# Recurrence scans stay on VectorE while the output mixing and gating of the EMA branch move to GpSimd; hi-part copies of the sorted half jobs move to ScalarE

A Trainium2 kernel in raw Bass, reviewed for correctness before it was run.

## The reference

~~~python
import numpy as np
import jax
import jax.numpy as jnp
def _softmax(x, axis=-1):
    return jax.nn.softmax(x, axis=axis)
def _gelu(x):
    return jax.nn.gelu(x, approximate=True)
def _silu(x):
    return jax.nn.silu(x)
def _sigmoid(x):
    return jax.nn.sigmoid(x)
def _layernorm(x, axis=-1, eps=1e-05):
    m = jnp.mean(x, axis=axis, keepdims=True)
    v = jnp.var(x, axis=axis, keepdims=True)
    return (x - m) / jnp.sqrt(v + eps)
def _scatter_add(tgt, idx, src, axis=0):
    return tgt.at[idx].add(src)
def _segment_sum(src, seg, n):
    return jax.ops.segment_sum(src, seg, n)
kernel_name = 'mk_prb_d1_jaxref_r8_6bd542'
def setup_inputs(seed: int=0):
    np.random.seed(seed)
    _w = jnp.asarray
    def _L0_attn_setup():
        import jax, jax.numpy as jnp
        import numpy as np
        import math
        EMBED_DIM = 128
        NDIM = 2
        SCALE = math.sqrt(1.0 / NDIM)
        def _ema_kernel(delta, alpha, beta, gamma, length):
            p = jax.nn.sigmoid(delta)
            a = jax.nn.sigmoid(alpha)
            q = 1.0 - p * a
            t = jnp.arange(length, dtype=q.dtype)
            vander = t[None, None, :] * jnp.log(q)
            kernel = p * beta * jnp.exp(vander)
            return jnp.einsum('dnl,dn->dl', kernel, gamma * SCALE)
        key = jax.random.key(seed)
        ks = jax.random.split(key, 6)
        B, S, D, N = (4, 1024, EMBED_DIM, NDIM)
        x = jax.random.normal(ks[0], (B, S, D), dtype=jnp.float32)
        delta = 0.2 * jax.random.normal(ks[1], (D, N, 1), dtype=jnp.float32)
        alpha = 0.2 * jax.random.normal(ks[2], (D, N, 1), dtype=jnp.float32)
        val = jnp.where(jnp.arange(N) % 2 == 1, -1.0, 1.0).reshape(N, 1).astype(jnp.float32)
        beta = 0.02 * jax.random.normal(ks[3], (D, N, 1), dtype=jnp.float32) + val
        gamma = jax.random.normal(ks[4], (D, N), dtype=jnp.float32)
        omega = jax.random.normal(ks[5], (D,), dtype=jnp.float32)
        return {'x': x, 'delta': delta, 'alpha': alpha, 'beta': beta, 'gamma': gamma, 'omega': omega}
    _L0_attn_in = _L0_attn_setup()
    def _L0_ffn_setup():
        import jax, jax.numpy as jnp
        import numpy as np
        B, S, H, F, E, R, TOPK = (4, 256, 128, 512, 4, 4, 2)
        def _more_forward(x, Wg, bg, W1, b1, W2, b2):
            b, s, h = x.shape
            cur = x
            for r in range(R):
                flat = cur.reshape(-1, h)
                logits = flat @ Wg[r] + bg[r]
                vals, idx = jax.lax.top_k(logits, TOPK)
                w = jax.nn.softmax(vals, axis=-1)
                cw = jnp.sum(jax.nn.one_hot(idx, E, dtype=flat.dtype) * w[..., None], axis=1)
                hmid = jax.nn.gelu(jnp.einsum('nh,ehf->enf', flat, W1) + b1[:, None, :])
                y = jnp.einsum('enf,efh->enh', hmid, W2) + b2[:, None, :]
                out = jnp.einsum('ne,enh->nh', cw, y)
                cur = cur + out.reshape(b, s, h)
            return cur
        key = jax.random.key(seed)
        ks = jax.random.split(key, 8)
        scale = 0.02
        return {'x': jax.random.normal(ks[0], (B, S, H), dtype=jnp.float32), 'Wg': jax.random.normal(ks[1], (R, H, E), dtype=jnp.float32) * scale, 'bg': jnp.zeros((R, E), dtype=jnp.float32), 'W1': jax.random.normal(ks[2], (E, H, F), dtype=jnp.float32) * scale, 'b1': jnp.zeros((E, F), dtype=jnp.float32), 'W2': jax.random.normal(ks[3], (E, F, H), dtype=jnp.float32) * scale, 'b2': jnp.zeros((E, H), dtype=jnp.float32)}
    _L0_ffn_in = _L0_ffn_setup()
    _d = {'L0_attn_x': _L0_attn_in['x'], 'L0_attn_delta': _L0_attn_in['delta'], 'L0_attn_alpha': _L0_attn_in['alpha'], 'L0_attn_beta': _L0_attn_in['beta'], 'L0_attn_gamma': _L0_attn_in['gamma'], 'L0_attn_omega': _L0_attn_in['omega'], 'L0_ffn_Wg': _L0_ffn_in['Wg'], 'L0_ffn_bg': _L0_ffn_in['bg'], 'L0_ffn_W1': _L0_ffn_in['W1'], 'L0_ffn_b1': _L0_ffn_in['b1'], 'L0_ffn_W2': _L0_ffn_in['W2'], 'L0_ffn_b2': _L0_ffn_in['b2']}
    _x0 = _d['L0_attn_x']
    _d['L0_attn_x'] = jax.random.normal(jax.random.fold_in(jax.random.key(seed), 1), (8, 512, 128), dtype=_x0.dtype)
    del _x0
    return _d
def reference(L0_attn_x, L0_attn_delta, L0_attn_alpha, L0_attn_beta, L0_attn_gamma, L0_attn_omega, L0_ffn_Wg, L0_ffn_bg, L0_ffn_W1, L0_ffn_b1, L0_ffn_W2, L0_ffn_b2):
    def _L0_attn_ref(x, delta, alpha, beta, gamma, omega):
        import jax, jax.numpy as jnp
        import numpy as np
        import math
        EMBED_DIM = 128
        NDIM = 2
        SCALE = math.sqrt(1.0 / NDIM)
        def _ema_kernel(delta, alpha, beta, gamma, length):
            p = jax.nn.sigmoid(delta)
            a = jax.nn.sigmoid(alpha)
            q = 1.0 - p * a
            t = jnp.arange(length, dtype=q.dtype)
            vander = t[None, None, :] * jnp.log(q)
            kernel = p * beta * jnp.exp(vander)
            return jnp.einsum('dnl,dn->dl', kernel, gamma * SCALE)
        B, S, D = x.shape
        residual = x * omega
        xt = jnp.transpose(x, (0, 2, 1))
        k = _ema_kernel(delta, alpha, beta, gamma, S)
        n = 2 * S
        k_f = jnp.fft.rfft(k.astype(jnp.float32), n=n)
        x_f = jnp.fft.rfft(xt.astype(jnp.float32), n=n)
        out = jnp.fft.irfft(x_f * k_f, n=n)[..., :S]
        out = out.astype(x.dtype)
        return jax.nn.silu(jnp.transpose(out, (0, 2, 1)) + residual)
    def _L0_ffn_ref(x, Wg, bg, W1, b1, W2, b2):
        import jax, jax.numpy as jnp
        import numpy as np
        B, S, H, F, E, R, TOPK = (4, 256, 128, 512, 4, 4, 2)
        def _more_forward(x, Wg, bg, W1, b1, W2, b2):
            b, s, h = x.shape
            cur = x
            for r in range(R):
                flat = cur.reshape(-1, h)
                logits = flat @ Wg[r] + bg[r]
                vals, idx = jax.lax.top_k(logits, TOPK)
                w = jax.nn.softmax(vals, axis=-1)
                cw = jnp.sum(jax.nn.one_hot(idx, E, dtype=flat.dtype) * w[..., None], axis=1)
                hmid = jax.nn.gelu(jnp.einsum('nh,ehf->enf', flat, W1) + b1[:, None, :])
                y = jnp.einsum('enf,efh->enh', hmid, W2) + b2[:, None, :]
                out = jnp.einsum('ne,enh->nh', cw, y)
                cur = cur + out.reshape(b, s, h)
            return cur
        return _more_forward(x, Wg, bg, W1, b1, W2, b2)
    x = L0_attn_x
    xn = _layernorm(x, axis=-1)
    x = x + _L0_attn_ref(xn, L0_attn_delta, L0_attn_alpha, L0_attn_beta, L0_attn_gamma, L0_attn_omega) + _L0_ffn_ref(xn, L0_ffn_Wg, L0_ffn_bg, L0_ffn_W1, L0_ffn_b1, L0_ffn_W2, L0_ffn_b2)
    return x
_drawn_inputs = setup_inputs
def setup_inputs(seed=0):
    import zlib
    import numpy as np
    out = dict(_drawn_inputs(seed))
    spreads = {'L0_ffn_bg': (0.0, 0.1), 'L0_ffn_b1': (0.0, 0.336), 'L0_ffn_b2': (0.0, 0.1)}
    factors = {'L0_attn_delta': 3.118, 'L0_attn_alpha': 3.766, 'L0_attn_beta': 8.0}
    for name, (base, spread) in spreads.items():
        noise = np.random.default_rng([zlib.crc32(name.encode()), seed]).standard_normal(out[name].shape)
        drawn = base * np.exp(spread * noise) if base else spread * noise
        out[name] = jnp.asarray(drawn.astype(out[name].dtype))
    for name, factor in factors.items():
        out[name] = (out[name] * factor).astype(out[name].dtype)
    return out
~~~

## The kernel before

This version passed the check below.

Parts that the change does not touch are left out, as marked.

~~~python
from contextlib import ExitStack
from collections import namedtuple
import concourse.bass as bass
from concourse import mybir
F32 = mybir.dt.float32
F32R = mybir.dt.float32r
BF16 = mybir.dt.bfloat16
I32 = mybir.dt.int32
ALU = mybir.AluOpType
ACT = mybir.ActivationFunctionType
AX_X = mybir.AxisListType.X
P = 128
E = 4
R = 4
FC = 4
BLK = 512
HALF = 256
TILES = 4
GROUPS = 2
NB = 4
NT = NB * TILES
GT = NB * BLK
CLASSES = 6
EXTRAS = 5
LAG = 3
ZR = 4
YR = 2
WR = 3
GR = 4
TR = 4
RW = 133
ID_COL = 128
GATE_COL = 129
LN_EPS = 1e-05
RSQRT_MAGIC = 0x5F3759DF
NEWTON = 3
RSQRT_STEPS = 3 + 3 * NEWTON
EMA_STEPS = 7
CH = 256
ZERO_GATE = NB * E * BLK
PHASES = [(0, 0), (1, 0), (0, 1), (1, 1), (0, 2), (1, 2), (0, 3), (1, 3)]
PAIRS = [(0, 1), (0, 2), (0, 3), (1, 3), (2, 3), (1, 2)]
SORTED_JOBS = [("F", 0), ("F", 1), ("X", 0), ("X", 1), ("F", 2), ("X", 2), ("F", 3), ("X", 3), ("F", 4),
               ("X", 4), ("F", 5), ("F", 6), ("F", 7)]
Job = namedtuple("Job", "p g kind i b e n")
def job_list():
    jobs, first = [], []
    for p, (g, r) in enumerate(PHASES):
        first.append(len(jobs))
        if p == 0:
            jobs += [Job(p, g, "D", i, i // E, i % E, BLK) for i in range(NB * E)]
        else:
            jobs += [Job(p, g, kind, i, i // 2 if kind == "F" else None, None, BLK if kind == "F" else HALF)
                     for kind, i in SORTED_JOBS]
    return jobs, first
JOBS, FIRST = job_list()
DENSE = FIRST[1]
NJ = len(JOBS)
STEPS = FC * NJ
FINAL_PHASES = (6, 7)
def hi_on_dve(s):
    job, c = JOBS[s // FC], s % FC
    return c % 2 == 1 if job.kind == "X" else job.kind == "D" and c == 3 and s // FC % 2 == 1
def at(p, j, c):
    return FIRST[p] + j, c
def places():
    t = {("N", 0): (-1, 0), ("N", 1): (1, 1), ("N", 2): (1, 3), ("N", 3): (2, 1),
         ("N", 4): (4, 3), ("N", 5): (5, 1), ("N", 6): (5, 3), ("N", 7): (6, 1),
         ("P", 0, 0): (10, 1), ("P", 0, 1): (11, 1), ("P", 0, 2): (13, 1), ("P", 0, 3): at(1, 1, 0)}
    for b in range(NB):
        t["G", 0, b] = [(0, 1), (4, 1), (5, 2), (6, 0)][b]
    for b in range(NB):
        t["I", 1, b] = [(14, 0), (14, 1), (14, 3), (15, 1)][b]
    for p in range(1, 8):
        t["G", p, 0] = (15, 2) if p == 1 else at(p - 1, 11, 1)
        t["P", p, 0] = at(p, 11, 2)
        t["P", p, 1] = at(p, 11, 3)
        t["P", p, 2] = at(p, 12, 2)
        t["P", p, 3] = at(p + 1, 1, 0) if p < 7 else (NJ, 0)
        if p >= 2:
            for b in range(NB):
                t["I", p, b] = at(p - 1, *[(9, 2), (10, 0), (10, 2), (11, 0)][b])
    for c in range(16):
        p, k = 1 + c // 3, c % 3
        t["A", c] = at(p, *[(7, 1), (10, 1), (12, 0)][k])
    return dict(sorted(t.items(), key=lambda kv: kv[1]))
T_AT = places()
T_TURN = {name: n for n, name in enumerate(T_AT)}
def later(place, steps):
    s = place[0] * FC + place[1] + steps
    return s // FC, s % FC
S_AT = {}
for _name, _at in T_AT.items():
    if _name[0] in "NI" and _name != ("N", 0):
        S_AT[_name] = later(_at, 1)
    elif _name[0] == "P" and _name[1] not in FINAL_PHASES:
        S_AT[_name] = later(_at, 0)
S_AT = dict(sorted(S_AT.items(), key=lambda kv: kv[1]))
S_TURN = {("N", 0): 0} | {name: n + 1 for n, name in enumerate(S_AT)}
L_AT = {name: later(place, 4 if name[0] == "N" else 3) for name, place in S_AT.items() if name[0] in "NP"}
L_AT = dict(sorted(L_AT.items(), key=lambda kv: kv[1]))
L_TURN = {("N", 0): 0} | {name: n + 1 for n, name in enumerate(L_AT)}
Gate = namedtuple("Gate", "key g r b0 nb start")
GATES = [Gate(("N", 0), 0, 0, 0, 1, None), Gate(("N", 1), 0, 0, 1, 1, (2, 3)), Gate(("N", 2), 0, 0, 2, 2, (4, 0)),
         Gate(("N", 4), 1, 0, 0, 2, (7, 0)), Gate(("N", 6), 1, 0, 2, 2, (8, 0))]
for _p in range(6):
    _g, _r = PHASES[_p]
    GATES.append(Gate(("P", _p, 0), _g, _r + 1, 0, 2, (14, 2) if _p == 0 else at(_p, 12, 3)))
    GATES.append(Gate(("P", _p, 2), _g, _r + 1, 2, 2, at(_p + 1, 2, 1)))
G_TURN = {gate.key: n for n, gate in enumerate(GATES)}
def gate_of(name):
    for n, gate in enumerate(GATES):
        if gate.key[:-1] == name[:-1] and gate.key[-1] <= name[-1] < gate.key[-1] + gate.nb:
            return n
    raise KeyError(name)
RANK_AT = {p: (9, 2) if p == 1 else at(p - 1, 4, 0) for p in range(1, 8)}
LAST_GATE = {p: G_TURN["N", 6] if p == 1 else G_TURN["P", p - 2, 2] for p in range(1, 8)}
G_EVENTS = [name for name in T_AT if name[0] == "G"]
MISC = [((-1, 0), 1, "logits", ("N", 0)), ((-1, 1), 0, "gates", 0)]
# ... lines 120 to 123 left out
MISC = [(kind, key) for _, _, kind, key in sorted(MISC, key=lambda entry: entry[:2])]
def misc_before(kind, key, other):
    return sum(k == other for k, _ in MISC[:MISC.index((kind, key))])
EMA_AT = [[(4, 0), (4, 1), (4, 2), (4, 3), (6, 0), (6, 2)], [(6, 3), (8, 0), (8, 1), (8, 2), (8, 3), (10, 0)],
          [(10, 1), (10, 2), (10, 3), (11, 0), (11, 1), (11, 3)]]
EMA_TANH_AT = [(6, 1), (9, 0), (11, 2)]
TABLE_AT = [(7, 0), (7, 2), (8, 0), (9, 0)]
TABLE_STEPS = 19
GATE_STEPS = 10
CLASS_STEPS = 3
SCATTERS_A_STEP = 2
CT = {"hhi": (0, 8), "hlo": (8, 16), "mid": (16, 20), "number": (20, 25), "row": (25, 33), "pair": (33, 45),
      "holds": (45, 69), "extra": (69, 165), "one": (165, 197)}
def ema_and_routed_ffn_kernel(nc, x, delta, alpha, beta, gamma, omega, Wg, bg, W1, b1, W2, b2, out):
    B, T, H = x.shape
    F = W1.shape[2]
    N = delta.shape[1]
    EMA_SCALE = (1.0 / N) ** 0.5
    ROWS = E * FC + E + 1
# ... lines 143 to 146 left out
    with ExitStack() as ctx:
        def sb(name, shape, dt=F32):
            return ctx.enter_context(nc.sbuf_tensor(name, shape, dt))
        def ps(name, shape):
            return ctx.enter_context(nc.psum_tensor(name, shape, F32))
        def sem(name):
            return ctx.enter_context(nc.semaphore(name))
# ... lines 154 to 159 left out
        sorted_rows = [nc.dram_tensor(f"sorted_rows{g}", [GT, RW], F32, kind="Internal").ap() for g in range(GROUPS)]
        gate_rows = [nc.dram_tensor(f"gate_rows{g}", [ZERO_GATE + HALF], F32, kind="Internal").ap()
# ... lines 162 to 246 left out
        total_ps = misc[:, 352:352 + CLASSES]
        omega_col = cols[:, E * FC + E:ROWS]
        x_in = [sem(f"x_in{n}") for n in range(4)]
        w1_in = [sem(f"w1_in{e}") for e in range(E)]
# ... lines 251 to 277 left out
        ema_exp = sem("ema_exp")
        ema_chain = sem("ema_chain")
        q_ready = sem("q_ready")
        state_copied = sem("state_copied")
# ... lines 282 to 288 left out
        added = sem("added")
        spare_full = sem("spare_full")
        spare_free = sem("spare_free")
        cur_hi_ready = sem("cur_hi_ready")
        cur_ready = sem("cur_ready")
        logits_full = sem("logits_full")
        logits_taken = sem("logits_taken")
        gate_step = sem("gate_step")
        gap_done = sem("gap_done")
        gate_arg_done = sem("gate_arg_done")
        tanh_done = sem("tanh_done")
        gate_ready = sem("gate_ready")
        class_step = sem("class_step")
        member_ready = sem("member_ready")
        rank_full = sem("rank_full")
        rank_step = sem("rank_step")
        rank_taken = sem("rank_taken")
        position_ready = sem("position_ready")
        ident_ready = sem("ident_ready")
        table_step = sem("table_step")
        table_ready = sem("table_ready")
        ema_step = sem("ema_step")
        pre_tanh_done = sem("pre_tanh_done")
        def wait(eng, s, value):
            if value > 0:
                eng.wait_ge(s, value)
        def block_cols(b):
            return slice(b * BLK, (b + 1) * BLK)
        def tiles_of(b, nb=1):
            return slice(b * TILES, (b + nb) * TILES)
        def w1(job, c):
            w = w_all[:, job.e] if job.kind == "D" else w_job[:, slot(job)]
            return w[:, c * P:(c + 1) * P], w[:, F + c * P:F + (c + 1) * P]
        def w2(job, c):
            w = w_all[:, job.e] if job.kind == "D" else w_job[:, slot(job)]
            return w[:, 2 * F + c * P:2 * F + (c + 1) * P], w[:, 3 * F + c * P:3 * F + (c + 1) * P]
        def slot(job):
            return (FIRST[job.p] + turn_in_phase(job) - DENSE) % WR
        def turn_in_phase(job):
            return SORTED_JOBS.index((job.kind, job.i))
        def uses(j):
            return (j - DENSE) // WR + 1
        def hi_count(s, on_dve):
            return sum(hi_on_dve(n) == on_dve for n in range(s + 1))
        def block_done(p, b):
            return E * (b + 1) if p == 0 else FIRST[p] + (10, 10, 11, 13)[b]
        def where(name):
            if name[0] == "N":
                return name[1] // NB, name[1] % NB
            return PHASES[name[1]][0], name[2]
        def gate_stores(n):
            return n + 1 + sum(NB - 1 for name in G_EVENTS[:n + 1] if name[1] > 0)
        def tables_before(n):
            return sum(LAST_GATE[p] < n for p in range(1, 8))
        block = ctx.enter_context(nc.Block())
        @block.sync
        def _(sp):
# ... lines 346 to 360 left out
            def from_table(p, k, top):
                sp.reg_load(number, table_i[p % 2][0:1, k:k + 1])
                return sp.snap(number, min_val=0, max_val=top)
            def job_weights(j):
                job = JOBS[j]
# ... lines 366 to 373 left out
                if j >= DENSE + WR:
                    sp.wait_ge(z_full, FC * (j - WR + 1))
                sp.dma_start(w_job[:, n, 0:2 * F].bitcast(F32),
                             w_all[:, bass.ds(e, 1), 0:2 * F].rearrange("p o f -> p (o f)").bitcast(F32)
# ... lines 378 to 387 left out
            def gates_out(name):
                n = G_EVENTS.index(name)
                b0, nb = (name[2], 1) if name[1] == 0 else (0, NB)
                sp.wait_ge(spare_free, T_TURN[name] + 1)
                for b in range(b0, b0 + nb):
                    k = (b - b0) * TILES
# ... lines 394 to 408 left out
            def store_x(b):
                sp.wait_ge(spare_free, T_TURN["A", 2 * b + 1] + 1)
                sp.dma_start(out_v[b], x_tok[:, tiles_of(b), :]).then_inc(x_stored, 16)
            sp.wait_ge(consts, 5)
# ... lines 413 to 430 left out
        def _(pool):
# ... lines 432 to 479 left out
            def part(name):
                return ct[0:1, CT[name][0]:CT[name][1]]
            def count_up(out_ap, pattern, base):
                pool.iota(out_ap, pattern=pattern, base=base, channel_multiplier=0,
# ... lines 484 to 503 left out
            def scan_multiplier():
                pool.wait_ge(consts, 5)
                pool.wait_ge(q_ready, 1)
                for n in range(N):
                    pool.tensor_scalar(q_tab[:, n, :], zeros[:], ema_q[:, n:n + 1], None, ALU.add).then_inc(consts, 1)
                pool.wait_ge(consts, 5 + N)
                pool.memset(q_tab[:, :, 0:1], 0.0).then_inc(q_ready, 1)
# ... lines 511 to 517 left out
            def state_copy(b):
                pool.wait_ge(spare_free, T_TURN["N", b] + 1)
                pool.tensor_copy(state[0][:, block_cols(b)], xn_T[:, block_cols(b)]).then_inc(state_copied, 1)
            def split_lo(name):
                g, b = where(name)
                src = xn_T[:, name[1] * BLK:(name[1] + 1) * BLK] if name[0] == "N" else state[g][:, block_cols(b)]
                pool.wait_ge(cur_hi_ready, S_TURN[name] + 1)
                pool.tensor_tensor(cur_lo[g][:, block_cols(b)], src, cur_hi[g][:, block_cols(b)].bitcast(F32),
                                   ALU.subtract).then_inc(cur_ready, 1)
            half_at = pool.alloc_register("half_at")
            def add(j):
                job = JOBS[j]
                if job.kind == "X":
                    if job.i == 0:
                        pool.wait_ge(table_ready, job.p)
                    pool.reg_load(half_at, table_i[job.p % 2][0:1, 21 + job.i:22 + job.i])
                    cols_at = bass.ds(pool.snap(half_at, min_val=0, max_val=GT - HALF), HALF)
                else:
                    cols_at = block_cols(job.b)
                pool.wait_ge(combined, j + 1)
                wait(pool, added, j)
                if job.kind == "D":
                    pool.wait_ge(state_copied, job.b + 1)
                pool.tensor_tensor(state[job.g][:, cols_at], state[job.g][:, cols_at], weighted[:, j % TR, 0:job.n],
                                   ALU.add).then_inc(added, 1)
            def scatter(p, t):
                g = PHASES[p][0]
                if t == 0:
                    pool.wait_ge(position_ready, p)
                    pool.wait_ge(gate_ready, LAST_GATE[p] + 1)
                    if p == 1:
                        pool.wait_ge(xn_ready, B)
                        pool.wait_ge(row_consts, 6)
                    else:
                        pool.wait_ge(spare_free, T_TURN["P", p - 2, NB - 1] + 1)
                pool.indirect_dma_start(sorted_rows[g], bass.IndirectOffsetOnAxis(ap=position_i[g][:, t:t + 1], axis=0),
                                        rows[g][:, t, :], None).then_inc(scattered, 16)
            def load_sorted(p):
                g = PHASES[p][0]
                pool.wait_ge(scattered, 16 * NT * p)
                for b in range(NB):
# ... lines 559 to 561 left out
            def finish(p, b):
                g = PHASES[p][0]
                if b == 0:
                    pool.wait_ge(ident_ready, p - 5)
                    pool.wait_ge(x_stored, 16 * B)
                pool.wait_ge(spare_free, T_TURN["P", p, b] + 1)
                for t in range(b * TILES, (b + 1) * TILES):
                    pool.indirect_dma_start(out_rows, bass.IndirectOffsetOnAxis(ap=ident_i[g][:, t:t + 1], axis=0),
                                            rows[g][:, t, 0:H], None, compute_op=ALU.add).then_inc(out_done, 16)
            state_copy(0)
            for j in range(NJ):
                for c in range(FC):
                    if c == 2 and j > 0:
                        add(j - 1)
                    if (j, c) == (0, 0):
# ... lines 577 to 584 left out
                    if (j, c) == (4, 1):
                        sort_consts()
                    if (j, c) == (6, 3):
                        job_consts()
                    for name, when in S_AT.items():
                        if when == (j, c):
                            if name[0] == "N" and name[1] < NB:
                                state_copy(name[1])
                            split_lo(name)
                    for p in range(1, 8):
                        for t in range(NT):
                            if later(RANK_AT[p], 3 + t // SCATTERS_A_STEP) == (j, c):
                                scatter(p, t)
                        if (j, c) == ((12, 3) if p == 1 else at(p - 1, 7, 0)):
                            load_sorted(p)
                    for p in FINAL_PHASES:
                        for b in range(NB):
                            if later(T_AT["P", p, b], 2) == (j, c):
                                finish(p, b)
            add(NJ - 1)
            for b in range(NB):
                if later(T_AT["P", 7, b], 2) >= (NJ, 0):
                    finish(7, b)
            pool.wait_ge(out_done, 16 * B * TILES)
        @block.scalar
        def _(act):
            act.dma_start(w1_raw[:, 0], W1[0]).then_inc(w1_in[0], 16)
            for n, v in enumerate((delta, alpha)):
                act.dma_start(ema_in[:, n, :], v.rearrange("d n o -> d (n o)")).then_inc(ema_coef_in, 16)
            act.dma_start(side[0:E * FC, :], b1.rearrange("e (c p) -> (e c) p", p=P)).then_inc(side_in, 16)
            act.dma_start(side[E * FC:E * FC + E, :], b2).then_inc(side_in, 16)
            act.dma_start(side[E * FC + E:ROWS, :], omega.rearrange("(o p) -> o p", o=1)).then_inc(side_in, 16)
            def split_weights_hi(e):
                act.wait_ge(w1_in[e], 16)
                nc.scalar.copy(w_all[:, e, 0:F], w1_raw[:, e]).then_inc(w_hi, 1)
                act.wait_ge(w2_in[e], 16)
                nc.scalar.copy(w_all[:, e, 2 * F:3 * F], w2_raw[:, e]).then_inc(w_hi, 1)
            def from_spare(name):
                act.wait_ge(spare_full, T_TURN[name] + 1)
                if name == ("N", 0):
                    act.wait_ge(cur_ready, 1)
                g, b = where(name)
                if name[0] == "N":
                    dst = xn_T[:, name[1] * BLK:(name[1] + 1) * BLK]
                    src = spare[:]
                elif name[0] == "I":
                    dst, src = state[g][:, block_cols(b)], spare[:]
                elif name[0] == "G":
                    n = G_EVENTS.index(name)
                    wait(act, gate_rows_out, 16 * gate_stores(n - 1))
                    nt = TILES if name[1] == 0 else NT
                    dst, src = gate_T[0:nt, :], spare[0:nt, :]
# ... lines 637 to 640 left out
            split_weights_hi(0)
            act.wait_ge(ema_coef_in, 16 * 2)
            nc.scalar.activation(ema_e[:], ema_in[:, 0:2, :], ACT.Exp, scale=-1.0).then_inc(ema_exp, 1)
            act.wait_ge(consts, 2)
            nc.scalar.activation(warm[:], ident[:, 0:1], ACT.Gelu_apprx_tanh)
            act.wait_ge(side_psum, 1)
            nc.scalar.copy(cols[:], misc[:, 0:ROWS]).then_inc(cols_ready, 1)
            split_weights_hi(1)
            from_spare(("N", 0))
            act.wait_ge(cols_ready, 1)
            nc.scalar.copy(b_all[:, :, 0:FC], cols[:, 0:E * FC].rearrange("p (e c) -> p e c", c=FC)).then_inc(b_ready, 1)
            nc.scalar.copy(b_all[:, :, FC:FC + 1].rearrange("p e o -> p (e o)"),
                           cols[:, E * FC:E * FC + E]).then_inc(b_ready, 1)
            act.wait_ge(b_ready, 2)
            def gate_tanh_of(n):
                gate = GATES[n]
                act.wait_ge(gate_arg_done, n + 1)
                nc.scalar.activation(gate_tanh[:, tiles_of(gate.b0, gate.nb), :],
                                     gate_arg[:, tiles_of(gate.b0, gate.nb), :], ACT.Tanh).then_inc(tanh_done, 1)
            def attention_tanh(c):
                act.wait_ge(ema_step, EMA_STEPS * (c + 1))
                nc.scalar.activation(pre_tanh[:], pre[:], ACT.Tanh).then_inc(pre_tanh_done, 1)
            for j, job in enumerate(JOBS):
                for c in range(FC):
                    s = FC * j + c
                    zs = z[:, s % ZR, 0:job.n]
                    if c == 0 and job.kind != "D":
                        act.wait_ge(job_b_in[slot(job)], 16 * uses(j))
                    bias = b_all[:, job.e, c:c + 1] if job.kind == "D" else b_job[:, slot(job), c:c + 1]
                    act.wait_ge(z_full, s + 1)
                    nc.scalar.activation(zs, zs, ACT.Gelu_apprx_tanh, bias=bias).then_inc(gelu_done, 1)
                    if not hi_on_dve(s):
                        act.wait_ge(gelu_done, s + 1)
                        nc.scalar.copy(h_hi[:, s % ZR, 0:job.n], zs).then_inc(hi_act, 1)
                    if s == 0:
                        gate_tanh_of(0)
                    for name, when in T_AT.items():
                        if name[0] != "A" and name != ("N", 0) and when == (j, c):
                            from_spare(name)
                    for n, gate in enumerate(GATES):
                        if n > 0 and later(gate.start, 4) == (j, c):
                            gate_tanh_of(n)
                    for chunk in range(16):
                        if at(1 + chunk // 3, *EMA_TANH_AT[chunk % 3]) == (j, c):
                            attention_tanh(chunk)
            from_spare(("P", 7, NB - 1))
        @block.vector
        def _(dve):
# ... lines 689 to 697 left out
            def ln_rsqrt(k, b0, nb):
                here = tiles_of(b0, nb)
                n0 = RSQRT_STEPS * k
                dve.wait_ge(stats, 2 * (b0 + nb))
                dve.tensor_scalar(var_eps[:, here], mv[:, here, 1], LN_EPS, None, ALU.add).then_inc(rstd_step, 1)
                dve.wait_ge(rstd_step, n0 + 1)
                dve.tensor_scalar(half_bits[:, here], var_eps[:, here].bitcast(I32), 1, None,
                                  ALU.logical_shift_right).then_inc(rstd_step, 1)
                dve.wait_ge(rstd_step, n0 + 2)
# ... lines 707 to 730 left out
            dve.tensor_tensor(wg_split[:, :, 1, :], wg_raw[:], wg_split[:, :, 0, :].bitcast(F32),
                              ALU.subtract).then_inc(wg_ready, 1)
            dve.wait_ge(spare_full, 1)
            dve.tensor_copy(cur_hi[0][:, 0:BLK], spare[:]).then_inc(cur_hi_ready, 1)
            dve.wait_ge(cur_hi_ready, 1)
# ... lines 736 to 740 left out
            def ema_coefficients():
                dve.wait_ge(ema_exp, 1)
                dve.wait_ge(ema_out_in, 32)
                dve.tensor_scalar(ema_s[:], ema_e[:], 1.0, None, ALU.add).then_inc(ema_chain, 1)
                dve.wait_ge(ema_chain, 1)
                dve.reciprocal(ema_e[:], ema_s[:]).then_inc(ema_chain, 1)
                dve.wait_ge(ema_chain, 2)
                dve.tensor_tensor(ema_pa[:], ema_e[:, 0, :], ema_e[:, 1, :], ALU.mult).then_inc(ema_chain, 1)
                dve.wait_ge(ema_chain, 3)
                dve.tensor_scalar(ema_q[:], ema_pa[:], -1.0, 1.0, ALU.mult, ALU.add).then_inc(q_ready, 1)
                dve.tensor_tensor(ema_c[:, 0, :], ema_e[:, 0, :], ema_in[:, 2, :], ALU.mult).then_inc(ema_chain, 1)
                dve.tensor_scalar(ema_c[:, 1, :], ema_in[:, 3, :], EMA_SCALE, 0.5, ALU.mult,
                                  ALU.mult).then_inc(ema_chain, 1)
                dve.wait_ge(ema_chain, 5)
                dve.tensor_tensor(ema_c[:, 2, :], ema_c[:, 0, :], ema_c[:, 1, :], ALU.mult).then_inc(ema_chain, 1)
                dve.wait_ge(cols_ready, 1)
                dve.tensor_scalar(omega_half[:], omega_col, 0.5, None, ALU.mult).then_inc(ema_chain, 1)
            def gates(n, part):
                key, g, r, b0, nb, _ = GATES[n]
# ... lines 760 to 853 left out
            def table(p, part):
# ... lines 855 to 908 left out
                if part == 3:
# ... lines 910 to 917 left out
                    dve.tensor_copy(table_i[p % 2][:, 0:26], table_f[:, 0:26])
                    dve.tensor_scalar(table_i[p % 2][:, 26:31], table_f[:, 26:31], float(ZERO_GATE), None,
                                      ALU.add).then_inc(table_ready, 1)
            def idents(p):
# ... lines 922 to 926 left out
            def split_hi(name):
                g, b = where(name)
                src = xn_T[:, name[1] * BLK:(name[1] + 1) * BLK] if name[0] == "N" else state[g][:, block_cols(b)]
                if name[0] == "P":
                    dve.wait_ge(added, block_done(name[1], b))
                else:
                    dve.wait_ge(spare_free, T_TURN[name] + 1)
                dve.tensor_copy(cur_hi[g][:, block_cols(b)], src).then_inc(cur_hi_ready, 1)
            def combine(j):
                job = JOBS[j]
                b2_col = b_all[:, job.e, FC:FC + 1] if job.kind == "D" else b_job[:, slot(job), FC:FC + 1]
                if j == 0:
                    dve.wait_ge(b_ready, 2)
                if job.kind != "D":
                    dve.wait_ge(job_b_in[slot(job)], 16 * uses(j))
                dve.wait_ge(y_full, j + 1)
                dve.wait_ge(gate_bc_in[j % GR], 16 * (j // GR + 1))
                wait(dve, added, j + 1 - TR)
                dve.scalar_tensor_tensor(out=weighted[:, j % TR, 0:job.n], in0=y[:, j % YR, 0:job.n], scalar=b2_col,
                                         in1=gate_bc[:, j % GR, 0:job.n], op0=ALU.add,
                                         op1=ALU.mult).then_inc(combined, 1)
            dve.memset(ema[:, :, 0:1], 0.0).then_inc(ema_step, 1)
            def attention(c, part):
                s0 = EMA_STEPS * c + 1
                chunk = slice(c * CH, (c + 1) * CH)
                half = slice(c % 2, c % 2 + CH)
                if part in (0, 1):
                    dve.wait_ge(q_ready, 2)
                    dve.wait_ge(ema_step, s0)
                    dve.tensor_tensor_scan(ema[:, part, 1:1 + CH], q_tab[:, part, half], xn_T[:, chunk],
                                           ema[:, part, 0:1], ALU.mult, ALU.add).then_inc(ema_step, 1)
                if part == 2:
                    dve.tensor_scalar(pre[:], xn_T[:, chunk], omega_half[:], None, ALU.mult).then_inc(ema_step, 1)
                    dve.wait_ge(ema_step, s0 + 2)
                    dve.tensor_copy(ema[:, :, 0:1], ema[:, :, CH:CH + 1]).then_inc(ema_step, 1)
                if part in (3, 4):
                    n = part - 3
                    dve.wait_ge(ema_step, s0 + 4 + n)
                    dve.scalar_tensor_tensor(out=pre[:], in0=ema[:, n, 1:1 + CH], scalar=ema_c[:, 2, n:n + 1],
                                             in1=pre[:], op0=ALU.mult, op1=ALU.add).then_inc(ema_step, 1)
                if part == 5:
                    dve.wait_ge(pre_tanh_done, c + 1)
                    if c >= 2:
                        dve.wait_ge(spare_full, T_TURN["A", c - 2] + 1)
                    dve.scalar_tensor_tensor(out=attn[:, c % 2, :], in0=pre_tanh[:], scalar=1.0, in1=pre[:],
                                             op0=ALU.add, op1=ALU.mult).then_inc(ema_step, 1)
            def add_attention(c):
                dve.wait_ge(spare_full, T_TURN["A", c] + 1)
                x_here = x_tok[:, 2 * c:2 * c + 2, :].rearrange("p t h -> p (t h)")
                dve.tensor_tensor(x_here, spare[:, 0:CH], x_here, ALU.add).then_inc(spare_free, 1)
            for part in range(4):
                gates(0, part)
            for j, job in enumerate(JOBS):
                for c in range(FC):
                    s = FC * j + c
                    zs = z[:, s % ZR, 0:job.n]
                    hs = h_hi[:, s % ZR, 0:job.n]
                    if hi_on_dve(s):
                        dve.wait_ge(gelu_done, s + 1)
                        dve.tensor_copy(hs, zs).then_inc(hi_dve, 1)
                        dve.wait_ge(hi_dve, hi_count(s, True))
                    else:
                        dve.wait_ge(hi_act, hi_count(s, False))
                    dve.tensor_tensor(h_lo[:, s % ZR, 0:job.n], zs, hs.bitcast(F32), ALU.subtract).then_inc(lo_done, 1)
                    if c == 1 and j > 0:
                        combine(j - 1)
                    if (j, c) == (0, 0):
# ... lines 994 to 1012 left out
                    for n, gate in enumerate(GATES):
                        for part in range(4):
                            if n > 0 and later(gate.start, part) == (j, c):
                                gates(n, part)
                        if n > 0 and later(gate.start, 5) == (j, c):
                            gate_weights(n)
                            if n >= 3:
                                classes(n)
                    for p in range(1, 8):
                        if later(RANK_AT[p], -1) == (j, c):
                            count_members(p)
                        for part in range(2):
                            if later(RANK_AT[p], 1 + part) == (j, c):
                                positions(p, part)
                        for part in range(4):
                            if ((10 + part, 3) if p == 1 else at(p - 1, *TABLE_AT[part])) == (j, c):
                                table(p, part)
                    for p in FINAL_PHASES:
                        if at(p, 5, 0) == (j, c):
                            idents(p)
                    for chunk in range(16):
                        for part in range(6):
                            if at(1 + chunk // 3, *EMA_AT[chunk % 3][part]) == (j, c):
                                attention(chunk, part)
                        if T_AT["A", chunk] == (j, c):
                            add_attention(chunk)
            combine(NJ - 1)
        @block.tensor
        def _(pe):
            pe.wait_ge(consts, 2)
            def warm_up(count):
                for _ in range(count):
                    pe.transpose(z[:, ZR - 1, 0:P], ident[:], ident[:])
            def to_spare(name):
                turn = T_TURN[name]
                wait(pe, spare_free, turn)
                if name == ("N", 1):
                    pe.wait_ge(cur_ready, 1)
                if name[0] == "N":
# ... lines 1052 to 1059 left out
                    g, b = where(name)
                    pe.wait_ge(row_in[b], 16 * name[1])
                    src = [rows[g][:, b * TILES + t, 0:H] for t in range(TILES)]
                elif name[0] == "G":
                    g, b = where(name)
                    if name[1] == 0:
                        pe.wait_ge(gate_ready, (1, 2, 3, 3)[b])
                        here = tiles_of(b)
                    else:
                        for k in range(NB):
                            pe.wait_ge(row_in[k], 16 * name[1])
                        here = tiles_of(0, NB)
                    src = [rows[g][:, here, GATE_COL + e:GATE_COL + e + 1].rearrange("p t o -> p (t o)") for e in range(E)]
                else:
                    chunk = name[1]
                    pe.wait_ge(ema_step, EMA_STEPS * (chunk + 1) + 1)
                    src = [attn[:, chunk % 2, t * P:(t + 1) * P] for t in range(CH // P)]
                for t, part in enumerate(src):
                    ins = pe.transpose(spare[0:part.shape[1], t * P:(t + 1) * P], part, ident[:])
                ins.then_inc(spare_full, 1)
            def logits(name):
                g, b = where(name)
                n = gate_of(name)
                wait(pe, logits_taken, misc_before("logits", name, "gates"))
                wait(pe, rank_taken, misc_before("logits", name, "places"))
                if n == 0:
                    pe.wait_ge(wg_ready, 2)
                    pe.wait_ge(cols_ready, 1)
                pe.wait_ge(cur_ready, S_TURN[name] + 1)
                w = wg_split[:, GATES[n].r, :, :].rearrange("p s e -> p (s e)")
                for t in range(TILES):
                    here = slice(b * BLK + t * P, b * BLK + (t + 1) * P)
                    dst = logit_ps[g][:, b * TILES + t].rearrange("p s e -> p (s e)")
                    pe.matmul(dst, cur_hi[g][:, here], w, start=True, stop=False)
# ... lines 1094 to 1110 left out
            def up(s):
                j, c = divmod(s, FC)
                job = JOBS[j]
                if c == 0:
                    if job.kind == "D" and job.e == 0:
                        pe.wait_ge(cur_ready, S_TURN["N", job.b] + 1)
                    if job.kind == "F":
                        pe.wait_ge(cur_ready, S_TURN["I", job.p, job.b] + 1)
                    if job.kind == "X":
                        pe.wait_ge(cur_ready, S_TURN["I", job.p, NB - 1] + 1)
                    if job.kind == "D" and job.b == 0:
                        pe.wait_ge(w_lo, 2 * job.e + 1)
                    if job.kind != "D":
# ... lines 1124 to 1130 left out
            def down(s):
                j, c = divmod(s, FC)
                job = JOBS[j]
                if c == 0:
                    if job.kind == "D" and job.b == 0:
                        pe.wait_ge(w_lo, 2 * job.e + 2)
                    if job.kind != "D":
# ... lines 1138 to 1174 left out
_INS = ['L0_attn_x', 'L0_attn_delta', 'L0_attn_alpha', 'L0_attn_beta', 'L0_attn_gamma', 'L0_attn_omega',
        'L0_ffn_Wg', 'L0_ffn_bg', 'L0_ffn_W1', 'L0_ffn_b1', 'L0_ffn_W2', 'L0_ffn_b2']
_OUTS = [((8, 512, 128), 'float32')]
def kernel(**inputs):
# ... lines 1179 to 1184 left out
    for name in _INS:
        a = _np.ascontiguousarray(inputs[name])
        arrays[f"in_{name}_dram"] = a
        args.append(nc.dram_tensor(f"in_{name}_dram", a.shape, _mybir.dt.from_np(a.dtype), kind="ExternalInput").ap())
    for i, (shape, dtype) in enumerate(_OUTS):
        dt = _mybir.dt.from_np(_np.dtype(dtype))
        args.append(nc.dram_tensor(f"out_{i}_dram", shape, dt, kind="ExternalOutput").ap())
# ... lines 1192 to 1196 left out
~~~

## The change

The change takes load off the Vector engine during the sorted phases. VectorE keeps the two scans and the carry copy of each 256-column chunk. The omega term, the two weighted sums and the final `pre * (1 + tanh)` become plain `tensor_scalar` and `tensor_tensor` instructions on GpSimd. The semaphore `ema_step` is split into `ema_scanned` (VectorE, 3 per chunk) and `ema_mixed` (GpSimd, 7 per chunk), and the hi copies of X jobs all go to ScalarE.

~~~diff
--- before.py
+++ after.py
@@ -34,9 +34,10 @@
 LN_EPS = 1e-05
 RSQRT_MAGIC = 0x5F3759DF
 NEWTON = 3
 RSQRT_STEPS = 3 + 3 * NEWTON
-EMA_STEPS = 7
+SCAN_STEPS = 3
+MIX_STEPS = 7
 CH = 256
 ZERO_GATE = NB * E * BLK
 PHASES = [(0, 0), (1, 0), (0, 1), (1, 1), (0, 2), (1, 2), (0, 3), (1, 3)]
 PAIRS = [(0, 1), (0, 2), (0, 3), (1, 3), (2, 3), (1, 2)]
@@ -59,9 +60,9 @@
 STEPS = FC * NJ
 FINAL_PHASES = (6, 7)
 def hi_on_dve(s):
     job, c = JOBS[s // FC], s % FC
-    return c % 2 == 1 if job.kind == "X" else job.kind == "D" and c == 3 and s // FC % 2 == 1
+    return job.kind == "D" and c == 3 and s // FC % 2 == 1
 def at(p, j, c):
     return FIRST[p] + j, c
 def places():
     t = {("N", 0): (-1, 0), ("N", 1): (1, 1), ("N", 2): (1, 3), ("N", 3): (2, 1),
@@ -306,9 +307,10 @@
         position_ready = sem("position_ready")
         ident_ready = sem("ident_ready")
         table_step = sem("table_step")
         table_ready = sem("table_ready")
-        ema_step = sem("ema_step")
+        ema_scanned = sem("ema_scanned")
+        ema_mixed = sem("ema_mixed")
         pre_tanh_done = sem("pre_tanh_done")
         def wait(eng, s, value):
             if value > 0:
                 eng.wait_ge(s, value)
@@ -539,8 +541,29 @@
                 if job.kind == "D":
                     pool.wait_ge(state_copied, job.b + 1)
                 pool.tensor_tensor(state[job.g][:, cols_at], state[job.g][:, cols_at], weighted[:, j % TR, 0:job.n],
                                    ALU.add).then_inc(added, 1)
+            def attention_mix(c, part):
+                s0 = MIX_STEPS * c
+                chunk = slice(c * CH, (c + 1) * CH)
+                if part == 2:
+                    pool.wait_ge(ema_chain, 7)
+                    pool.tensor_scalar(pre[:], xn_T[:, chunk], omega_half[:], None, ALU.mult).then_inc(ema_mixed, 1)
+                if part in (3, 4):
+                    n = part - 3
+                    if n == 0:
+                        pool.wait_ge(ema_scanned, SCAN_STEPS * (c + 1) + 1)
+                    pool.tensor_scalar(ema[:, n, 1:1 + CH], ema[:, n, 1:1 + CH], ema_c[:, 2, n:n + 1], None,
+                                       ALU.mult).then_inc(ema_mixed, 1)
+                    pool.wait_ge(ema_mixed, s0 + 2 + 2 * n)
+                    pool.tensor_tensor(pre[:], pre[:], ema[:, n, 1:1 + CH], ALU.add).then_inc(ema_mixed, 1)
+                if part == 5:
+                    pool.wait_ge(pre_tanh_done, c + 1)
+                    if c >= 2:
+                        pool.wait_ge(spare_full, T_TURN["A", c - 2] + 1)
+                    pool.tensor_tensor(attn[:, c % 2, :], pre_tanh[:], pre[:], ALU.mult).then_inc(ema_mixed, 1)
+                    pool.wait_ge(ema_mixed, s0 + 6)
+                    pool.tensor_tensor(attn[:, c % 2, :], attn[:, c % 2, :], pre[:], ALU.add).then_inc(ema_mixed, 1)
             def scatter(p, t):
                 g = PHASES[p][0]
                 if t == 0:
                     pool.wait_ge(position_ready, p)
@@ -596,8 +619,12 @@
                             if later(RANK_AT[p], 3 + t // SCATTERS_A_STEP) == (j, c):
                                 scatter(p, t)
                         if (j, c) == ((12, 3) if p == 1 else at(p - 1, 7, 0)):
                             load_sorted(p)
+                    for chunk in range(16):
+                        for stage in range(2, 6):
+                            if at(1 + chunk // 3, *EMA_AT[chunk % 3][stage]) == (j, c):
+                                attention_mix(chunk, stage)
                     for p in FINAL_PHASES:
                         for b in range(NB):
                             if later(T_AT["P", p, b], 2) == (j, c):
                                 finish(p, b)
@@ -657,9 +684,9 @@
                 act.wait_ge(gate_arg_done, n + 1)
                 nc.scalar.activation(gate_tanh[:, tiles_of(gate.b0, gate.nb), :],
                                      gate_arg[:, tiles_of(gate.b0, gate.nb), :], ACT.Tanh).then_inc(tanh_done, 1)
             def attention_tanh(c):
-                act.wait_ge(ema_step, EMA_STEPS * (c + 1))
+                act.wait_ge(ema_mixed, MIX_STEPS * c + 5)
                 nc.scalar.activation(pre_tanh[:], pre[:], ACT.Tanh).then_inc(pre_tanh_done, 1)
             for j, job in enumerate(JOBS):
                 for c in range(FC):
                     s = FC * j + c
@@ -944,33 +971,23 @@
                 wait(dve, added, j + 1 - TR)
                 dve.scalar_tensor_tensor(out=weighted[:, j % TR, 0:job.n], in0=y[:, j % YR, 0:job.n], scalar=b2_col,
                                          in1=gate_bc[:, j % GR, 0:job.n], op0=ALU.add,
                                          op1=ALU.mult).then_inc(combined, 1)
-            dve.memset(ema[:, :, 0:1], 0.0).then_inc(ema_step, 1)
-            def attention(c, part):
-                s0 = EMA_STEPS * c + 1
+            dve.memset(ema[:, :, 0:1], 0.0).then_inc(ema_scanned, 1)
+            def attention_scan(c, part):
+                s0 = SCAN_STEPS * c + 1
                 chunk = slice(c * CH, (c + 1) * CH)
                 half = slice(c % 2, c % 2 + CH)
                 if part in (0, 1):
                     dve.wait_ge(q_ready, 2)
-                    dve.wait_ge(ema_step, s0)
+                    dve.wait_ge(ema_scanned, s0)
+                    if c > 0:
+                        dve.wait_ge(ema_mixed, MIX_STEPS * c - 2)
                     dve.tensor_tensor_scan(ema[:, part, 1:1 + CH], q_tab[:, part, half], xn_T[:, chunk],
-                                           ema[:, part, 0:1], ALU.mult, ALU.add).then_inc(ema_step, 1)
+                                           ema[:, part, 0:1], ALU.mult, ALU.add).then_inc(ema_scanned, 1)
                 if part == 2:
-                    dve.tensor_scalar(pre[:], xn_T[:, chunk], omega_half[:], None, ALU.mult).then_inc(ema_step, 1)
-                    dve.wait_ge(ema_step, s0 + 2)
-                    dve.tensor_copy(ema[:, :, 0:1], ema[:, :, CH:CH + 1]).then_inc(ema_step, 1)
-                if part in (3, 4):
-                    n = part - 3
-                    dve.wait_ge(ema_step, s0 + 4 + n)
-                    dve.scalar_tensor_tensor(out=pre[:], in0=ema[:, n, 1:1 + CH], scalar=ema_c[:, 2, n:n + 1],
-                                             in1=pre[:], op0=ALU.mult, op1=ALU.add).then_inc(ema_step, 1)
-                if part == 5:
-                    dve.wait_ge(pre_tanh_done, c + 1)
-                    if c >= 2:
-                        dve.wait_ge(spare_full, T_TURN["A", c - 2] + 1)
-                    dve.scalar_tensor_tensor(out=attn[:, c % 2, :], in0=pre_tanh[:], scalar=1.0, in1=pre[:],
-                                             op0=ALU.add, op1=ALU.mult).then_inc(ema_step, 1)
+                    dve.wait_ge(ema_scanned, s0 + 2)
+                    dve.tensor_copy(ema[:, :, 0:1], ema[:, :, CH:CH + 1]).then_inc(ema_scanned, 1)
             def add_attention(c):
                 dve.wait_ge(spare_full, T_TURN["A", c] + 1)
                 x_here = x_tok[:, 2 * c:2 * c + 2, :].rearrange("p t h -> p (t h)")
                 dve.tensor_tensor(x_here, spare[:, 0:CH], x_here, ALU.add).then_inc(spare_free, 1)
@@ -1030,11 +1047,11 @@
                     for p in FINAL_PHASES:
                         if at(p, 5, 0) == (j, c):
                             idents(p)
                     for chunk in range(16):
-                        for part in range(6):
+                        for part in range(3):
                             if at(1 + chunk // 3, *EMA_AT[chunk % 3][part]) == (j, c):
-                                attention(chunk, part)
+                                attention_scan(chunk, part)
                         if T_AT["A", chunk] == (j, c):
                             add_attention(chunk)
             combine(NJ - 1)
         @block.tensor
@@ -1071,9 +1088,9 @@
                         here = tiles_of(0, NB)
                     src = [rows[g][:, here, GATE_COL + e:GATE_COL + e + 1].rearrange("p t o -> p (t o)") for e in range(E)]
                 else:
                     chunk = name[1]
-                    pe.wait_ge(ema_step, EMA_STEPS * (chunk + 1) + 1)
+                    pe.wait_ge(ema_mixed, MIX_STEPS * (chunk + 1))
                     src = [attn[:, chunk % 2, t * P:(t + 1) * P] for t in range(CH // P)]
                 for t, part in enumerate(src):
                     ins = pe.transpose(spare[0:part.shape[1], t * P:(t + 1) * P], part, ident[:])
                 ins.then_inc(spare_full, 1)
~~~

## The check

The check is the build for the chip, then a run in the instruction-level simulator with its race detector on. The run must end, and the outputs must be finite and agree with the reference within bounds. The ways it can end:

A. it passes
B. a data race: two accesses to the same memory (SBUF, PSUM or DRAM) that nothing orders, a PSUM bank conflict among them
C. a semaphore race: a wait that different increments can meet, or an increment or clear that is not ordered with a wait and can change what the wait sees
D. deadlock or hang: instructions wait on each other for ever, whether the build finds the cycle, the simulator stops, or the run times out
E. NaN or inf turns up in an output or on the way
F. wrong values: finite, but they differ from the reference by more than the check allows
G. a read of memory that was never written or still holds another tile's data, or an access out of bounds
H. the build refuses the kernel: no space, an operand or instruction that the hardware rules do not allow, or a check of the builder such as low-precision accumulation
I. the chip stops the program with an error

## The review, before the run

**Counts on `ema_scanned`.** The memset gives 1, then scan, scan and carry copy give 3 per chunk. Scans of chunk c wait for 3c+1, so the previous carry has landed. The carry copy waits for `s0 + 2` = 3c+3, so both scans are done. GpSimd waits for `SCAN_STEPS * (c + 1) + 1` = 3c+4, which includes the carry copy.

That last value matters because GpSimd now scales `ema[:, n, 1:1 + CH]` in place. Column CH is the carry source, and it has been saved before it is scaled. The wait stands only in the n=0 stage, but n=1 follows on the same queue.

**Counts on `ema_mixed`.** Per chunk:
- Omega term: 7c+1.
- Scale and add for n=0: 7c+2, 7c+3.
- Scale and add for n=1: 7c+4, 7c+5.
- Gate multiply and add: 7c+6, 7c+7.

The inner waits `s0 + 2 + 2 * n` are 7c+2 and 7c+4, each covering the scale and the previous write of `pre`. ScalarE's tanh waits for 7c+5, when `pre` is final. The in-place `attn` add waits for 7c+6. TensorE waits for 7(c+1), when both gate instructions are done. The next scan waits for `MIX_STEPS * c - 2` = 7(c-1)+5, the last read of `ema`. Each semaphore has one incrementing engine.

**`pre` reused.** Stage 2 of chunk c overwrites `pre` with only `pool.wait_ge(ema_chain, 7)` in front of it. ScalarE's read of chunk c-1 is covered by `pre_tanh_done` in stage 5. GpSimd's own final add also reads `pre`, and no direct wait on 7c follows it. This is the place that deserves the least trust.

From chunk 0 to chunk 1, stage 5 is at (6,2) and the overwrite at (8,1). Between them GpSimd runs `add(6)` at (7,2), which waits for `combined`, hence `y_full` of job 6. The A0 transpose, which waited for `ema_mixed` 7, is at TensorE step (7,1). From chunk 1 to 2, A1 is at (10,1), `add(9)` at (10,2), and the overwrite is at (10,3). From chunk 2 to 3, A2 at (12,0) precedes `add(11)` at (12,2). The reuse is ordered through TensorE and VectorE, besides being in order on one engine over the same partitions.

**Other buffers.** `attn[:, c % 2]` waits for `spare_full` of A(c-2). `pre_tanh` is rewritten only after 7c+5, past its last reader at 7(c-1)+6. `omega_half` and `ema_c` are covered by `ema_chain` 7, and `ema_coefficients` makes exactly seven increments. GpSimd has already followed every `xn_T` block through its own `split_lo` waits.

**Deadlock.** ScalarE (6,1) needs GpSimd (6,0). GpSimd (6,2) needs VectorE (6,1) and ScalarE (6,1). TensorE (7,1) needs GpSimd (6,2).

The tight place is phase step 11. ScalarE (11,2) needs GpSimd (11,1), whose `split_lo` may need VectorE (11,1), which needs `y_full` from TensorE (10,3). That needs ScalarE only through (10,3). No cycle appears. A15 ends at phase 6 (7,1), before `finish` waits for `x_stored`.

**X jobs' hi copies.** `hi_count` follows the changed predicate. ScalarE already writes `h_hi` for F jobs under the same `z_full` protection, so slot reuse is unchanged.

**Operand rules.** The Trainium skill's PSUM page bars GpSimd from PSUM. `z`, `y`, `spare` and `misc` appear to use all eight banks, and `misc` has no 256 free columns, so the mixing buffers must be in SBUF. GpSimd already uses `tensor_scalar` with a `[P, 1]` pointer and an in-place `tensor_tensor`. The loop variable `stage` avoids shadowing the helper `part` in that block.

**Numerics.** `tanh * pre + pre` replaces `(tanh + 1) * pre`; the difference is fp32 rounding. Every element is written before it is read.

The remaining risk is in the omitted allocation lines (aliasing) and the detector's view of same-engine reuse.

Chances: A 86%, B 6%, C 1%, D 3%, E 0.5%, F 1.5%, G 0.5%, H 1%, I 0.5%.

Forecast: A.

## The result

The version failed with a data race.

~~~text
RaceCondition: Single-core race (core 0)
WRITE(pre) without proper synchronization with prior op READ(pre) which is Pool instruction #188, but this WRITE is only synchronized with Pool instructions through #187.
Prior Instruction I-3658 :  PL TensorTensor wait:S[ema_mixed]>=6 out=[dt.float32@attn_set:[[512, 128], [1, 256]]] in=[dt.float32@attn_set:[[512, 128], [1, 256]], dt.float32@pre_set:[[256, 128], [1, 256]]] op=AluOpType.add  update:S[ema_mixed]++1
Current Instruction I-3668 :  PL TensorScalarPtr wait:S[ema_chain]>=7 out=[dt.float32@pre_set:[[256, 128], [1, 256]]] in=[dt.float32@xn_T_set+256:[[4096, 128], [1, 256]], dt.float32@omega_half_set:[[1, 128], [1, 1]]] op0=AluOpType.mult reverse0=False op1=AluOpType.bypass reverse1=False apply_transpose=False is_tensor_scalar_addr=False is_scalar_tensor_tensor=False is_tensor_tensor_scan=False negate_second_output=False  update:S[ema_mixed]++1
~~~

## The repair

A later version passed the same check. Against the failing version:

~~~diff
--- before.py
+++ after.py
@@ -541,18 +541,19 @@
                 if job.kind == "D":
                     pool.wait_ge(state_copied, job.b + 1)
                 pool.tensor_tensor(state[job.g][:, cols_at], state[job.g][:, cols_at], weighted[:, j % TR, 0:job.n],
                                    ALU.add).then_inc(added, 1)
             def attention_mix(c, part):
                 s0 = MIX_STEPS * c
                 chunk = slice(c * CH, (c + 1) * CH)
                 if part == 2:
                     pool.wait_ge(ema_chain, 7)
+                    wait(pool, ema_mixed, s0)
                     pool.tensor_scalar(pre[:], xn_T[:, chunk], omega_half[:], None, ALU.mult).then_inc(ema_mixed, 1)
                 if part in (3, 4):
                     n = part - 3
                     if n == 0:
                         pool.wait_ge(ema_scanned, SCAN_STEPS * (c + 1) + 1)
                     pool.tensor_scalar(ema[:, n, 1:1 + CH], ema[:, n, 1:1 + CH], ema_c[:, 2, n:n + 1], None,
                                        ALU.mult).then_inc(ema_mixed, 1)
                     pool.wait_ge(ema_mixed, s0 + 2 + 2 * n)
                     pool.tensor_tensor(pre[:], pre[:], ema[:, n, 1:1 + CH], ALU.add).then_inc(ema_mixed, 1)
~~~

## Why

**The fault.** `pre` is one buffer used by every chunk. The last read of it in a chunk is GpSimd's final gating add:

`pool.tensor_tensor(attn[:, c % 2, :], attn[:, c % 2, :], pre[:], ALU.add).then_inc(ema_mixed, 1)`

The next chunk overwrites it in stage 2, behind a single wait:

`pool.wait_ge(ema_chain, 7)`
`pool.tensor_scalar(pre[:], xn_T[:, chunk], omega_half[:], None, ALU.mult).then_inc(ema_mixed, 1)`

`ema_chain` is counted up by VectorE in `ema_coefficients`. It says nothing about any GpSimd read of `pre`.

**The message worked out.** The prior instruction waits for `ema_mixed>=6`. That is `s0 + 6` with `MIX_STEPS * c` = 0, so it is the final add of chunk 0. The current instruction reads `xn_T_set+256`. Since `CH` is 256, it is the omega term of chunk 1.

The final add brings `ema_mixed` to 7. GpSimd's last wait on that semaphore before the overwrite was the 6 on the final add itself, which covers the gating multiply. This fits the tool's "only synchronized with Pool instructions through #187" against a read at #188, taking #187 to be that multiply.

**What the change lost.** Before it, `ema_step` counted scans and mixing together. Each scan waited for `EMA_STEPS * c + 1`, which is 8 for chunk 1: the memset plus all seven steps of chunk 0. That included the last read of `pre`. Part 2 followed the scans on the same queue, so its write was ordered without a wait of its own.

After the split, the scans wait on VectorE for `ema_scanned` and for `MIX_STEPS * c - 2`. That value is 5 for chunk 1 and stops short of the gating. The mixing moved to GpSimd, and no wait there took over the old duty.

**No other GpSimd wait shown covers that read directly.** The gating of chunk 0 is at phase step (6,2) and the overwrite at (8,1). In the GpSimd loop shown, the work between them is `load_sorted`, which waits on `scattered`, and one `add`.

That `add` waits on `added` for adds issued before the gating, and on `combined` from VectorE. A roundabout order from the chunk 0 transpose on TensorE through `y_full` and `combined` back to GpSimd comes too late: this `combined` needs `y_full` of job 6, which TensorE raises at (6,3), before the transpose at (7,1). The detector gave no credit for it.

**The repair.** It is one line, `wait(pool, ema_mixed, s0)`, in stage 2. `s0` is 7c, and only GpSimd increments `ema_mixed`. The value 7c is therefore reached exactly when the final add of chunk c-1 has completed. For chunk 0 the helper skips the wait.

It cannot block for ever on its own account, because all seven increments stand earlier in GpSimd's program. EMA_AT places stage 5 of a chunk before stage 2 of the next: (6,2) then (8,1), (10,0) then (10,3), and (11,3) then (4,2) of the next phase.

The line establishes the missing order directly; it does not hide the access from the checker. It is the only difference, and the repaired version passed. The hi copies moved to ScalarE, the `ema_scanned` counts, the in-place scaling of `ema` and the TensorE and ScalarE waits were left as they were.

**Not settled.** Two readings of the lost credit remain. The roundabout path may be broken in TensorE lines that are left out, or the detector may not carry GpSimd's own progress back through two other engines. Nothing shown decides between them.

## On a chip

Harm on a chip looks unlikely, but no chip run is shown. By the Trainium skill's GPSIMD Engine Reference, each Q7 core serves the same 16 partitions of every instruction and starts the next only after finishing its share of the one before. By the code, both accesses to `pre` are GpSimd elementwise operations on the same partitions, with other GpSimd work between them.

## The review in hindsight

The review found the right buffer and the right pair of instructions. It wrote that GpSimd's "own final add also reads `pre`, and no direct wait on 7c follows it" and called it the place of least trust. It then chose A.

The step that went wrong is "The reuse is ordered through TensorE and VectorE, besides being in order on one engine over the same partitions." Two things were assumed there. One is that there was such a path through two other engines back to GpSimd before the overwrite. The other is that queue order might count by itself.

The code argued against resting on queue order. `add` holds `wait(pool, added, j)`, a GpSimd wait on GpSimd's own earlier writes. The new stages 3 to 5 wait on `ema_mixed` between neighbouring GpSimd instructions.

A comparison with the removed lines would have shown the lost wait. The old scans waited for `ema_step` at 7c+1, which covered the final read of `pre`. The new code has no direct GpSimd wait of that reach in front of the stage 2 write.

## What to carry to other kernels

When one semaphore is split in two, or work moves to another engine, list for each old wait every access it covered, including write-after-read on reused buffers. Then name the new wait that covers each one. This race detector also reports two accesses on the same engine, as here on GpSimd, so a single buffer reused every trip there needs a wait or an explicit drain that reaches its last reader. If the only order found runs through other engines, prefer a direct wait on the reader's own increment.
